# A change to a kernel

A Trainium2 kernel in raw Bass. Each change is traced through the code before it is run; then its result is given, and at the end why.

## The inputs

The reference program's inputs, by name, type and shape:

~~~text
x: float32 [6250, 32]
src: int32 [200000]
dst: int32 [200000]
edge_attr_3: float32 [200000, 3]
edge_weight1: float32 [200000, 1]
L0_gnn_stn1_w: float32 [125, 1, 64]
L0_gnn_stn1_b: float32 [64]
L0_gnn_stn2_w: float32 [125, 64, 64]
L0_gnn_stn2_b: float32 [64]
L0_gnn_stn3_w: float32 [64, 64]
L0_gnn_stn3_b: float32 [64]
L0_gnn_stn4_w: float32 [64, 3]
L0_gnn_stn4_b: float32 [3]
L0_gnn_conv_w: float32 [125, 32, 32]
L0_gnn_conv_b: float32 [32]
L1_gnn_W1: float32 [96, 32]
L1_gnn_b1: float32 [32]
L1_gnn_W2: float32 [32, 32]
L1_gnn_b2: float32 [32]
L1_gnn_W3: float32 [32, 32]
L1_gnn_b3: float32 [32]
L1_gnn_W4: float32 [32, 32]
L1_gnn_b4: float32 [32]
~~~

## The kernel

This version passes the check below. Parts that the changes do not touch are left out, as marked.

~~~python
from contextlib import ExitStack
import numpy as np
import concourse.bass as bass
from concourse import mybir
F32 = mybir.dt.float32
F16 = mybir.dt.float16
BF16 = mybir.dt.bfloat16
I32 = mybir.dt.int32
U32 = mybir.dt.uint32
ALU = mybir.AluOpType
ACT = mybir.ActivationFunctionType
AX = mybir.AxisListType.X
PE, DVE, ACTE, POOL = (mybir.EngineType.PE, mybir.EngineType.DVE, mybir.EngineType.Activation,
                       mybir.EngineType.Pool)
ds = bass.ds
P = 128
N, F, H = 6250, 32, 64
E = 200000
ET = -(-E // (P * 32)) * 32
FULL_E, REST_E = E // ET, E % ET
SRC_SB, DST_SB = 256, 512
SRC_SHIFT, DST_SHIFT = 8, 9
NA, ND = -(-N // SRC_SB), -(-N // DST_SB)
NBUCK = NA * ND
NBLK = ND * DST_SB // P
FULL_BLK, REST = N // P, N % P
KS, K3 = 5, 125
CH = 16
def chunks_for(buckets):
    tiles = (E + (P - 1) * buckets) // P
# ... lines 31 to 37 left out
GSLOT = 16
GT = P // GSLOT
HI = N // 64 + 1
PAD_NODE = HI * 64 - 1
NCK = -(-(-(-(E + GSLOT * N) // GSLOT)) // (2 * P)) * 2
NTS = NCK * CH
ROW_W = 4
INFO_W = 3
# ... lines 46 to 50 left out
STEP = 8
DEEP = 4
ND1 = ND + 1
HB = NBLK // 2
STEPS = ET // STEP
# ... lines 56 to 63 stand in the diff
    def __init__(self, nc):
        self.nc = nc
class NormBuffers:
# ... lines 67 to 71 left out
class Steps:
    def __init__(self, eng, sem, base=0, turns=None):
        self.eng, self.sem, self.base, self.n, self.turns = eng, sem, base, 0, turns
    def add(self, ins):
        ins.then_inc(self.sem, 1)
        self.n += 1
    def wait(self):
        self.eng.wait_ge(self.sem, self.base + self.n)
        if self.turns is not None:
            self.eng.sem_inc(self.turns, 1)
    def do(self, ins):
        self.add(ins)
        self.wait()
# ... lines 85 to 89 left out
def held(pool, name, most):
    reg = pool.alloc_register(name)
    pool.reg_mov(reg, most)
    return pool.snap(reg)
# ... lines 94 to 111 left out
def program(nc, x, src, dst, attr, wt, stn1_w, stn1_b, stn2_w, stn2_b, stn3_w, stn3_b, stn4_w,
            stn4_b, conv_w, conv_b, W1, b1, W2, b2, W3, b3, W4, b4, out):
    root = ExitStack()
    with root:
        g = Program(nc=nc)
        def sb(name, shape, dt=F32, ctx=root):
            return ctx.enter_context(nc.sbuf_tensor(name, shape, dt))
        used = []
        def sem(name):
            used.append(nc.alloc_semaphore(name=name))
            return used[-1]
# ... lines 123 to 128 left out
        g.sb, g.sem = sb, sem
        g.spare = sb("spare", [1, 2 * DEEP])
        def open_sent(pool, sent, at=0):
# ... lines 132 to 137 left out
        g.near_ranked = nc.dram_tensor("near_by_rank", (RANKS, H + F), F32).ap()
        g.local_rows = nc.dram_tensor("local_rows", (2, NQ * P, P), F16).ap()
        g.edge_rows = nc.dram_tensor("edge_rows", (P * ET, EDGE_W), F32).ap()
# ... lines 141 to 147 stand in the diff
        g.near_h = nc.dram_tensor("near_h", (P * NTS, F), F32).ap()
        g.dst_rows = nc.dram_tensor("dst_rows", (NTS, P), F16).ap()
        g.t_rows = nc.dram_tensor("t_rows", (NBLK * P, 4), F32).ap()
        g.iota = sb("iota", [P, DST_SB], I32)
        g.iota16 = sb("iota16", [P, DST_SB], F16)
        g.iotaf = sb("iotaf", [P, DST_SB])
        g.nodecol_i = sb("nodecol_i", [P, NCOL], I32)
        g.nodecol = sb("nodecol", [P, NCOL])
        g.ident = sb("ident", [P, P])
        g.before = sb("before", [P, P], F16)
        g.beforef = sb("beforef", [P, P])
# ... lines 159 to 196 left out
            with ExitStack() as c1:
                second_layer(g, c1, W1, b1, W2, b2, W3, b3, W4, b4, out)
def sort_edges(g, c, x, src, dst, attr, wt):
# ... lines 200 to 212 stand in the diff
    HALF = STEP // 2
# ... lines 214 to 228 stand in the diff
    sbl = lambda n, s, d=F32: g.sb(n, s, d, loads)
# ... lines 230 to 243 stand in the diff
        @block.sync
        def _(sp):
            sp.wait_ge(s_zeroed, 1)
            for buf, flat, done in ((src_i, src, s_src), (dst_i, dst, s_dst)):
                sp.dma_start(buf[0:FULL_E, :],
                             flat[0:FULL_E * ET].rearrange("(p t) -> p t", p=FULL_E)).then_inc(done, 16)
                if REST_E:
                    sp.dma_start(buf[FULL_E:FULL_E + 1, 0:REST_E],
                                 flat[FULL_E * ET:E].rearrange("(o t) -> o t", o=1)).then_inc(done, 16)
            for buf, rows, done in ((attr_in[:, :, :], attr, s_attr), (wt_in[:, :].unsqueeze(2), wt, s_wt)):
                sp.dma_start(buf[0:FULL_E],
                             rows[0:FULL_E * ET, :].rearrange("(p t) k -> p t k", p=FULL_E)).then_inc(done, 16)
                if REST_E:
                    sp.dma_start(buf[FULL_E:FULL_E + 1, 0:REST_E],
                                 rows[FULL_E * ET:E, :].unsqueeze(0)).then_inc(done, 16)
# ... lines 259 to 264 left out
            for k in range(8):
                sp.dma_start(view[:, k * w:(k + 1) * w, :], no_edge[:, :, :]).then_inc(s_fill, 16)
            sp.dma_start(g.ranked[E:RANKS + GSLOT, :].rearrange("(p r) w -> p (r w)", r=GSLOT),
                         g.zero512[0:BLANK_E // GSLOT, 0:GSLOT * ROW_W]).then_inc(s_fill, 16)
            sp.dma_start(g.group_info.rearrange("(p t) w -> p (t w)", p=P),
# ... lines 270 to 275 stand in the diff
        @block.gpsimd
        def _(pool):
            pool.iota(g.iota[:, :], [[1, DST_SB]], 0, 0).then_inc(s_id, 1)
            pool.iota(g.nodecol_i[:, :], [[P, NCOL]], 0, 1).then_inc(s_id, 1)
# ... lines 280 to 291 left out
        def _(act):
            act.wait_ge(s_wt, PARTS * 16)
            act.activation(edge[:, :, 2], wt_in[:, :], ACT.Copy).then_inc(s_copied, 1)
        @block.vector
        def _(dve):
# ... lines 297 to 306 left out
            st.do(dve.tensor_copy(g.iotaf[:, :], g.iota[:, :]))
            st.add(dve.tensor_scalar(g.ident[:, :], g.iotaf[:, 0:P], g.nodecol[:, 0:1], None, ALU.is_equal))
            st.add(dve.tensor_scalar(g.before[:, :], g.iotaf[:, 0:P], g.nodecol[:, 0:1], None, ALU.is_gt))
# ... lines 310 to 332 stand in the diff
            st.do(dve.tensor_scalar(tmp_i[:, :], dst_i[:, :], DST_SHIFT, None, ALU.logical_shift_right))
            st.do(dve.tensor_copy(sd16[:, :], tmp_i[:, :]))
            st.do(dve.tensor_scalar(tmp_i[:, :], dst_i[:, :], DST_SB - 1, None, ALU.bitwise_and))
# ... lines 336 to 343 left out
        def _(pe):
# ... lines 345 to 349 left out
            with pe.Fori(0, STEPS // 2) as i:
                for half in range(2):
                    pe.wait_ge(s_hot, i * 2 + half + 1)
# ... lines 353 to 369 stand in the diff
    count_b, count_a = sbt("count_b", [P, NQ]), sbt("count_a", [P, NQ])
    block_of = sbt("block_of_tile", [P, NQ], I32)
# ... lines 372 to 411 stand in the diff
            st.add(dve.tensor_copy(node[:, :], node_i[:, :]))
            st.do(dve.tensor_scalar(group_i[:, :], degree[:, :], float(GSLOT - 1), None, ALU.add))
# ... lines 414 to 434 left out
            st.add(dve.scalar_tensor_tensor(info[:, :, 1], first[:, :], float(GSLOT), first_e[:, :], ALU.mult,
                                            ALU.subtract))
            st.add(dve.tensor_tensor(info[:, :, 2], first_e[:, :], degree[:, :], ALU.add))
# ... lines 438 to 449 stand in the diff
                dve.sem_inc(s_var, 1)
                dve.wait_ge(s_std, 1)
# ... lines 452 to 462 left out
                                           ALU.mult, ALU.add))
            st.do(dve.tensor_copy(block_of[:, :], count_b[:, :]))
# ... lines 465 to 501 stand in the diff
            sp.wait_ge(s_deg, 1)
            sp.dma_start(g.degrees[0:HI * 64, :].rearrange("(h l) o -> h (l o)", l=64), degree[:, :]).then_inc(s_put, 16)
            sp.wait_ge(s_ends, 1)
            sp.dma_start(g.bucket_ends.rearrange("(a d) -> a d", d=ND), cum_b[:, :]).then_inc(s_ends_in, 16)
# ... lines 506 to 518 stand in the diff
            sp.wait_ge(s_tab_in, 16)
            sp.wait_ge(s_put, 16)
            sp.wait_ge(s_edge_out, 16)
            sp.wait_ge(s_nodes, 32)
# ... lines 523 to 533 stand in the diff
    stage, idx = sb("rank_stage", [P, DEEP, STEP, ROW_W]), sb("rank_idx", [P, DEEP, STEP], U32)
    s_h_put = sem("s_h_rows_put")
    s_row, s_row_free = [sem(f"s_hi_rows{h}") for h in range(2)], sem("s_hi_rows_free")
    s_turned = sem("s_hots_turned")
    s_hots, s_table, s_cnt, s_gat = (sem(n) for n in ("s_hots_s", "s_start_table", "s_counted", "s_places"))
    s_chosen, s_idx, s_idx_b = sem("s_chosen"), sem("s_slot_idx"), sem("s_bucket_idx")
    s_stage, s_sent = sem("s_slot_stage"), [sem(f"s_slots_sent{r}") for r in range(DEEP)]
    s_dve3, s_tick, s_idx_out = sem("s_dve_sc"), sem("s_pool_turns_sc"), sem("s_bucket_idx_out")
# ... lines 542 to 548 left out
    with nc.Block() as block:
        @block.sync
        def _(sp):
            sp.dma_start(g.h1_rows.rearrange("(b p) f -> p b f", p=P)[:, :, H:H + F], g.h[:, :, :]).then_inc(s_h_put, 16)
            with sp.Fori(0, STEPS // 2) as i:
# ... lines 554 to 567 stand in the diff
            sp.wait_ge(s_h_put, 16)
# ... lines 569 to 607 stand in the diff
                st.do(dve.tensor_scalar(high_i[:, :], place_i[:, STEP:2 * STEP], 7, None, ALU.logical_shift_right))
                dve.wait_ge(s_sent[r], i * (STEP * 16) + 16)
                st.add(dve.tensor_copy(idx[:, r, :], place_i[:, 0:STEP]))
                st.do(dve.scalar_tensor_tensor(idx_b[:, ds(k * STEP, STEP)], low_i[:, :], float(NT), high_i[:, :],
# ... lines 612 to 618 stand in the diff
                places(i, r)
            hots(0, 0, 1)
            all_steps(dve, step)
        @block.scalar
        def _(act):
            def step(i, r, follows):
# ... lines 625 to 635 stand in the diff
        @block.tensor
        def _(pe):
            pe.sem_inc(s_gat, 2)
            pe.sem_inc(s_cnt, 1)
            pe.sem_inc(s_chosen, 2)
# ... lines 641 to 662 stand in the diff
                pool.wait_ge(s_stage, k + 1)
                pool.wait_ge(s_idx, k + 1)
                pool.sem_inc(s_tick, 1)
                for q in range(STEP):
                    pool.indirect_dma_start(g.ranked, bass.IndirectOffsetOnAxis(idx[:, r, q:q + 1], 0),
                                            stage[:, r, q, :], None, bounds_check=last_rank,
                                            oob_is_err=False).then_inc(s_sent[r], 16)
# ... lines 670 to 675 stand in the diff
    sb = lambda n, s, d=F32: g.sb(n, s, d, c)
    blocks = [(b * P, min(P, NCK - b * P)) for b in range(-(-NCK // P))]
    NB = len(blocks)
    COL = NB * P + 1
    info_in, by_chunk = sb("info_in", [P, NB, P, INFO_W]), sb("by_chunk", [P, INFO_W, NB, P])
    one_row = sb("ones_row", [P, P])
    highest, earlier = sb("highest", [1, INFO_W, NB * P]), sb("earlier", [1, INFO_W, COL])
# ... lines 683 to 695 left out
    with nc.Block() as block:
        @block.sync
        def _(sp):
            for b, (c0, n) in enumerate(blocks):
                sp.dma_start(info_in[0:n, b, :, :].rearrange("c j w -> c (j w)"),
                             g.group_info[c0 * P:(c0 + n) * P, :].rearrange("(c j) w -> c (j w)", j=P)).then_inc(s_in, 16)
# ... lines 702 to 704 left out
        def _(dve):
# ... lines 706 to 712 left out
            st.wait()
# ... lines 714 to 717 left out
            st.wait()
# ... lines 719 to 724 left out
            st.wait()
# ... lines 726 to 732 left out
            st.wait()
            for b, (c0, n) in enumerate(blocks):
# ... lines 735 to 737 left out
                st.wait()
# ... lines 739 to 746 left out
            st.wait()
# ... lines 748 to 750 left out
            st.wait()
# ... lines 752 to 754 left out
            st.wait()
            for b, (c0, n) in enumerate(blocks):
                st.add(dve.tensor_scalar(by_chunk[0:n, 1, b, :], by_chunk[0:n, 1, b, :], float(E), None, ALU.min))
            st.wait()
# ... lines 759 to 764 left out
            st.wait()
# ... lines 766 to 784 left out
        def _(pe):
# ... lines 786 to 806 left out
            pe.matmul(ptr[:, 1, 0:NCK], g.onesf[:, :], base_f[:, :], start=True, stop=True).then_inc(s_wide, 1)
# ... lines 808 to 831 left out
def set_hats(dve, st, v):
# ... lines 833 to 836 left out
    st.wait()
class Sending:
    def __init__(self, g, c, tag):
        sb = lambda n, s, d=F32: g.sb(f"{tag}_{n}", s, d, c)
        self.rows, self.idx = sb("send_rows", [P, DEEP, STEP, EDGE_W]), sb("send_idx", [P, DEEP, STEP], U32)
# ... lines 842 to 848 left out
    at = total[:, :, :].rearrange("p b f -> p (b f)")[:, ds(block * width, 2 * width)]
    return dve.tensor_tensor(at, at, part, ALU.add)
def first_conv(g, c, stn1_w, stn1_b):
    nc, sem = g.nc, g.sem
    sb = lambda n, s, d=F32: g.sb(n, s, d, c)
# ... lines 854 to 857 left out
    sbl = lambda n, s, d=F32: g.sb(n, s, d, loop_bufs)
# ... lines 859 to 863 left out
    run_idx, s_run_idx = sbl("edge_run_idx", [P, 2], U32), sem("s_edge_run_idx")
# ... lines 865 to 870 left out
    hot = sbl("node_hot", [P, 2, 2 * P])
# ... lines 872 to 878 left out
    s_out, s_hot, s_node, s_added = (sem(n) for n in ("s_group_sums_out", "s_node_hot", "s_node_sums", "s_nodes_added"))
# ... lines 880 to 882 left out
        for half in range(2):
# ... lines 884 to 890 left out
    with ExitStack() as c_ps:
# ... lines 892 to 894 left out
        with nc.Block() as block:
# ... lines 896 to 909 left out
            def _(pool):
                last_run = held(pool, "last_edge_run", (RANKS - GSLOT) * ROW_W)
                def fetch(m):
# ... lines 913 to 917 left out
                    for s in range(2):
                        pool.indirect_dma_start(runs[:, s, :, :].rearrange("p k w -> p (k w)"), None,
                                                rank_runs(g.ranked),
                                                bass.IndirectOffsetOnAxis(run_idx[:, s:s + 1], 0),
                                                bounds_check=last_run, oob_is_err=False).then_inc(s_run, 16)
# ... lines 923 to 983 left out
                def add(k, half):
                    dve.wait_ge(s_node, k + 3)
                    dve.wait_ge(s_added, k + 1)
                    add_nodes(dve, g, pn[:, half, 0:2 * H], total, k, H).then_inc(s_added, 1)
# ... lines 988 to 1004 left out
            def _(act):
                def make_hats(k, half, pair):
# ... lines 1007 to 1020 left out
                    act.activation(hat[:, :, :, 2], away[:, half, :, :], ACT.Relu, bias=offsets[:, 0:1],
                                   scale=-1.0).then_inc(s_hats, 1)
# ... lines 1023 to 1091 left out
    NTR = -(-NTS // P)
    dst_i, part_i, low = sb("slot_dst", [P, NTS], I32), sb("slot_dst_part", [P, NTS], I32), sb("slot_dst_low", [P, NTS])
    rows16 = sb("rows16_dst", [P, 4, P], F16)
# ... lines 1095 to 1097 left out
    s_dve2, s_min, s_exp, s_h1, s_put = sem("s_dve_e"), sem("s_min1"), sem("s_exp1"), sem("s_h1"), sem("s_h1_put")
    with ExitStack() as c_ps:
        pd = c_ps.enter_context(nc.psum_tensor("pd1", [P, 2, 512], F32))
        with nc.Block() as block:
# ... lines 1102 to 1137 left out
            def _(sp):
                rows = g.h1_rows.rearrange("(b p) f -> p b f", p=P)
# ... lines 1140 to 1148 left out
def second_conv(g, c, w_dram):
    nc, sem = g.nc, g.sem
    sb = lambda n, s, d=F32: g.sb(f"c2_{n}", s, d, c)
# ... lines 1152 to 1154 left out
    HALF = CH // 2
    ROUNDS, TR = 4, CH // 4
# ... lines 1157 to 1171 left out
    turned, y = sb("group_out_turned", [P, P]), sb("group_out", [P, width])
    TURNS = EARLY // DEEP
    READY = NSB // 2
    hot = sb("node_hot", [P, 2 * P])
# ... lines 1176 to 1183 left out
    py = c.enter_context(nc.psum_tensor("c2_py", [P, 512], F32))
# ... lines 1185 to 1190 left out
        for half in range(2):
# ... lines 1192 to 1195 left out
        for half in range(2):
# ... lines 1197 to 1200 left out
    with nc.Block() as block:
# ... lines 1202 to 1243 left out
        def _(pool):
            last_node, last_run = held(pool, "last_node_of_h", NBLK * P - 1), held(pool, "last_near_run", (RANKS - GSLOT) * (H + F))
            last_place = held(pool, "last_early_place", P * NT - 1)
            def fetch(n, b, first):
# ... lines 1248 to 1251 left out
                for q in range(CH):
                    pool.indirect_dma_start(near[:, b, q, :], None, g.h1_rows,
                                            bass.IndirectOffsetOnAxis(idx[:, b, q:q + 1], 0),
                                            bounds_check=last_node, oob_is_err=False).then_inc(s_near[b], 16)
            def fetch_runs(m, stored):
# ... lines 1257 to 1263 left out
                for s in range(2):
                    pool.indirect_dma_start(runs[:, s, :, :].rearrange("p k f -> p (k f)").bitcast(I32), None,
                                            rank_runs(g.near_ranked).bitcast(I32),
                                            bass.IndirectOffsetOnAxis(run_idx[:, s:s + 1], 0),
                                            bounds_check=last_run, oob_is_err=False).then_inc(s_run, 16)
# ... lines 1269 to 1339 left out
            def add(k):
                dve.wait_ge(s_node, k + 1)
                dve.wait_ge(s_added, k + 1)
                add_nodes(dve, g, pn[:, 0:2 * width], total, k, width).then_inc(s_added, 1)
# ... lines 1344 to 1447 left out
    nc, sem = g.nc, g.sem
    sb = lambda n, s, d=F32: g.sb(n, s, d, c)
# ... lines 1450 to 1477 left out
    s_w, s_tr, s_hT, s_d3, s_h3 = sem("s_w34"), sem("s_tr2"), sem("s_hT"), sem("s_dense3"), sem("s_h3pre")
    s_dve, s_min, s_exp, s_elu, s_t = sem("s_dve_h"), sem("s_min3"), sem("s_exp3"), sem("s_elu3"), sem("s_t")
    s_ht, s_put = sem("s_ht_rows"), sem("s_ht_put")
# ... lines 1481 to 1549 left out
def third_conv(g, c, x, w_dram):
    nc, sem = g.nc, g.sem
    sb = lambda n, s, d=F32: g.sb(f"c3_{n}", s, d, c)
    sm = lambda n: sem(f"s_c3_{n}")
    KP = P // F
    HALF = CH // 2
    ROUNDS, TR = 4, CH // 4
# ... lines 1557 to 1570 left out
    turned, y = sb("group_out_turned", [P, P]), sb("group_out", [P, F])
    hot = sb("node_hot", [P, 2 * P])
# ... lines 1573 to 1575 left out
    rows = sb("dst_rows_in", [P, 2, CH * P], F16)
    hot_lo = sb("dst_hot", [P, 2, 2, CH * P], BF16)
    hot_hi, num_hi = sb("dst_hot_hi", [P, 2, CH, HB], F16), sb("dst_num_hi", [P, CH, HB], F16)
    chosen, moved = sb("t_chosen", [P, CH, HB, 3]), sb("t_of_dst", [P, CH, 3])
    s_w, s_set, s_dve = sm("w"), sm("set"), sm("dve")
    s_x = sm("x_again")
    s_back, s_row, s_own = ([sm(f"{n}{h}") for h in range(2)] for n in ("near_in", "dst_rows", "own_shifts_sent"))
# ... lines 1583 to 1591 left out
    py = c.enter_context(nc.psum_tensor("c3_py", [P, 512], F32))
# ... lines 1593 to 1600 left out
        for half in range(2):
# ... lines 1602 to 1756 left out
            def add(k):
                dve.wait_ge(s_node, k + 1)
                dve.wait_ge(s_added, k + 1)
                add_nodes(dve, g, pn, total, k, F).then_inc(s_added, 1)
# ... lines 1761 to 1934 left out
    nc, sem = g.nc, g.sem
    sb = lambda n, s, d=F32: g.sb(n, s, d, c)
    bv = sb("conv_bv", [P, F])
    ln = NormBuffers(mean=g.mean, var=g.var, std=g.std, sq=sb("ln_sq2", [P, NBLK, F]))
    s_b, s_dve, s_var, s_std = sem("s_conv_b"), sem("s_dve_l"), sem("s_var2"), sem("s_std2")
# ... lines 1940 to 1961 left out
    nc, sem = g.nc, g.sem
    rows16 = g.sb("rows16", [P, 2, P], F16, c)
    rest = g.sb("h_rest", [P, NBLK, F], F32, c)
    ptr = c.enter_context(nc.psum_tensor("ptr", [P, 2, 512], F32))
    s_edges, s_tr, s_tr16, s_rows_out = sem("s_edges_b"), sem("s_transposed"), sem("s_rows16"), sem("s_rows_out")
    s_dve, s_table = sem("s_dve_parts"), sem("s_tile_blocks_read")
# ... lines 1968 to 2005 left out
def second_layer(g, c, W1, b1, W2, b2, W3, b3, W4, b4, out):
    nc, sem = g.nc, g.sem
    sb = lambda n, s, d=F32: g.sb(n, s, d, c)
    NJD, NJS = DST_SB // P, SRC_SB // P
    SH = CH // 2
    LOOP = NT // SH // 2
    NBS = NA * NJS
    G = 4
# ... lines 2014 to 2024 left out
        rows = sb1("rows3", [P, 2, 2, SH * P], F16)
# ... lines 2026 to 2032 left out
        acc = c_ps.enter_context(nc.psum_tensor("acc_mi_mo", [P, 7 * 512], F32))
# ... lines 2034 to 2038 left out
        pg = c_ps.enter_context(nc.psum_tensor("pg3", [P, 512], F32))
# ... lines 2040 to 2042 left out
        s_row, s_row_free = [sem(f"s_rows3{h}") for h in range(2)], sem("s_rows3_free")
# ... lines 2044 to 2265 left out
    STACK = P // F
# ... lines 2267 to 2270 left out
    s_tr, s_in = sem("s_mlp_tr"), sem("s_mlp_in")
    s_mm, s_act = [sem(f"s_mlp_mm{n}") for n in range(4)], [sem(f"s_mlp_act{n}") for n in range(4)]
    s_back, s_res, s_out = sem("s_mlp_back"), sem("s_mlp_res"), sem("s_out")
# ... lines 2274 to 2385 left out
~~~

## The check

Each version is built for the chip and then run in the instruction-level simulator with its race detector on. The run must end, and the outputs must be finite and agree with the reference within bounds. A version can fail by a data race, a semaphore race, a deadlock, NaN or inf, wrong values, a read of memory that it has not written, or a refusal by the build. The simulator fills memory that was never written with NaN and refuses most reads of bytes that still belong to an earlier tile. The race detector takes semaphore waits and drains, with what follows from them, as order. Queue order serves between TensorE's matmuls and transposes, except in the row-tile case below; on another engine it does not order a compute instruction's write after an earlier compute instruction's read, whatever the distance. It also counts as data races, when nothing orders them, two engines on one PSUM bank and 32-partition quadrant, reads included; two matmuls from different row tiles of one tiling mode into one bank and quadrant; and two Pool instructions in which different Q7 cores both read or both write the same 16 partitions, the cores being counted from each operand's start partition. A wait on an engine's compute instruction covers its earlier compute instructions. Most reads of SBUF or PSUM bytes last written under another tensor's name are refused, padding included.

## Change 1, to the kernel above

~~~diff
--- before.py
+++ after.py
@@ -56,8 +56,8 @@
 EARLY = STEPS // DEEP // 4 * DEEP
 assert (STEPS - EARLY) // DEEP == NCK // DEEP and NCK % DEEP == 0
 FAR = 6.5e7
-ROWS, COLS = HI + NA, 64 + ND1
-assert ROWS <= P
+COLS = 64 + ND1
+assert HI <= P and 1 << SRC_SHIFT == 4 * 64
 EPS = 1e-5
 assert PAD_NODE >> SRC_SHIFT == NA - 1
 class Program:
@@ -141,7 +141,7 @@
         g.edge_idx = nc.dram_tensor("edge_idx", (P * ET,), U32).ap()
         g.bucket_ends = nc.dram_tensor("bucket_ends", (NBUCK,), F32).ap()
         g.tab_b = nc.dram_tensor("tab_b", (NQ * P,), I32).ap()
-        g.hi_rows = nc.dram_tensor("hi_rows", (2, ET, P), F16).ap()
+        g.hi_rows = nc.dram_tensor("hi_rows", (STEPS, P, STEP), F16).ap()
         g.degrees = nc.dram_tensor("degrees", (NBLK * P, 1), F32).ap()
         g.group_info = nc.dram_tensor("group_info", (NCK * P, INFO_W), F32).ap()
         g.h1_rows = nc.dram_tensor("h1_rows", (NBLK * P, H + F), F32).ap()
@@ -200,13 +200,15 @@
     nc, sem = g.nc, g.sem
     sb = lambda n, s, d=F32: g.sb(n, s, d, c)
     hi16, lo = sb("src_hi16", [P, ET], F16), sb("src_lo", [P, ET], F16)
-    sa16, sd16 = sb("src_block16", [P, ET], F16), sb("dst_block16", [P, ET], F16)
+    sd16 = sb("dst_block16", [P, ET], F16)
     row_of = sb("row_of_edge", [P, ET, ROW_W])
     num = sb("num_row", [P, max(HI, 64), STEP], F16)
-    of_s, of_b, row_b, row_no = (sb(n, [P, 1]) for n in ("rows_of_s", "rows_of_b", "row_in_b", "row_number"))
-    pick_b, shift_b = sb("pick_b", [P, NA]), sb("shift_b", [NA, P])
-    hot_row, hot_col = sb("hot_row", [P, 2, ROWS, STEP], F16), sb("hot_col", [P, 2, COLS, STEP], F16)
-    NTR = -(-ET // P)
+    block_i, block_col_i = sb("block_of_row_i", [P, P], I32), sb("block_of_row_col_i", [P, 1], I32)
+    block_f, block_col = sb("block_of_row", [P, P]), sb("block_of_row_col", [P, 1])
+    rows_of, block_of_row, earlier_row = sb("rows_of_block", [HI, NA]), sb("block_of_rows", [NA, HI]), sb("earlier_row", [HI, HI])
+    before_t = sb("before_by_tile", [P, P, STEP], F16)
+    hot_row, hot_col = sb("hot_row", [P, 2, HI, STEP], F16), sb("hot_col", [P, 2, COLS, STEP], F16)
+    first_u, info = sb("first_group_u", [HI, 64], U32), sb("info_s", [HI, 64, INFO_W])
     acc = c.enter_context(nc.psum_tensor("acc_s", [P, 2, 512], F32))
     ptr = c.enter_context(nc.psum_tensor("ptr_s", [P, 2, 512], F32))
     pg = c.enter_context(nc.psum_tensor("pg_s", [P, 2, 2, 512], F32))
@@ -214,15 +216,14 @@
     cells = [(q // HALF, q % HALF * COLS) for q in range(STEP)]
     by_tile = lambda t: t.rearrange("p b (t n) -> p b t n", n=COLS)
     def bucket_cells(eng, k, half):
-        for hot, first, n, of in ((hot_row, 0, HI, hi16), (hot_row, HI, NA, sa16), (hot_col, 0, 64, lo),
-                                  (hot_col, 64, ND1, sd16)):
+        for hot, first, n, of in ((hot_row, 0, HI, hi16), (hot_col, 0, 64, lo), (hot_col, 64, ND1, sd16)):
             last = eng.tensor_tensor(hot[:, half, first:first + n, :],
                                      of[:, ds(k * STEP, STEP)].unsqueeze(1).to_broadcast([P, n, STEP]),
                                      num[:, 0:n, :], ALU.is_equal)
         return last
     def count_up(pe, half):
         for q, (bank, at) in enumerate(cells):
-            last = pe.matmul(acc[0:ROWS, bank, at:at + COLS], hot_row[:, half, :, q], hot_col[:, half, :, q],
+            last = pe.matmul(acc[0:HI, bank, at:at + COLS], hot_row[:, half, :, q], hot_col[:, half, :, q],
                              start=False, stop=True, skip_group_check=True)
         return last
     loads = ExitStack()
@@ -230,14 +231,13 @@
     src_i, dst_i, tmp_i = (sbl(n, [P, ET], I32) for n in ("src_i", "dst_i", "tmp_i"))
     attr_in, wt_in = sbl("attr_in", [P, ET, 3]), sbl("wt_in", [P, ET])
     edge = sbl("edge", [P, ET, EDGE_W])
-    hi, sa = sbl("src_hi", [P, ET]), sbl("src_block", [P, ET])
     no_edge = sbl("no_edge", [P, NT // 8, EDGE_W])
-    rows16 = sbl("rows16_hi", [P, 4, P], F16)
     s_src, s_dst, s_attr, s_wt = sem("s_src_loaded"), sem("s_dst_loaded"), sem("s_attr_loaded"), sem("s_wt_loaded")
     s_nodes, s_id, s_zeroed, s_blank = sem("s_node_loads"), sem("s_iota"), sem("s_zeroed"), sem("s_blank")
     s_pool, s_dve, s_fill = sem("s_pool_a"), sem("s_dve_a"), sem("s_fill")
     s_hot, s_free, s_cells, s_rows = sem("s_hot_sa"), sem("s_hot_sa_free"), sem("s_cells"), sem("s_row_of_edge")
     s_copied, s_edge_out = sem("s_wt_copied"), sem("s_edge_rows_out")
+    s_hi, s_hi_out = sem("s_src_hi"), sem("s_hi_rows_out")
     PARTS = 1 + (REST_E > 0)
     FILLS = 16 * (8 + 1 + 2)
     with nc.Block() as block:
@@ -270,6 +270,10 @@
                          g.zero512[:, 0:NCK * INFO_W]).then_inc(s_fill, 16)
             sp.dma_start(g.degrees.rearrange("(p t) o -> p (t o)", p=P),
                          g.zero512[:, 0:NBLK]).then_inc(s_fill, 16)
+            sp.wait_ge(s_hi, 1)
+            with nc.allow_non_contiguous_dma(reason="eight tiles of a lane at a time"):
+                sp.dma_start(g.hi_rows.rearrange("s p t -> p s t"),
+                             hi16[:, :].rearrange("p (s t) -> p s t", t=STEP)).then_inc(s_hi_out, 16)
             sp.wait_ge(s_copied, 1)
             sp.wait_ge(s_cells, 1)
             sp.dma_start(g.edge_rows.rearrange("(p t) w -> p t w", p=P), edge[:, :, :]).then_inc(s_edge_out, 16)
@@ -310,23 +314,21 @@
             st.add(dve.tensor_scalar(g.beforef[:, :], g.iotaf[:, 0:P], g.nodecol[:, 0:1], None, ALU.is_gt))
             st.add(dve.tensor_scalar(g.negcol[:, :], g.nodecol[:, 0:1], -1.0, None, ALU.mult))
             st.add(dve.tensor_copy(num[:, :, :], g.iota16[:, 0:max(HI, 64)].unsqueeze(2).to_broadcast([P, max(HI, 64), STEP])))
-            st.add(dve.tensor_scalar(of_s[:, :], g.nodecol[:, 0:1], float(HI), None, ALU.is_lt))
-            st.add(dve.tensor_scalar(of_b[:, :], g.nodecol[:, 0:1], float(HI), None, ALU.is_ge))
-            st.add(dve.tensor_scalar(row_b[:, :], g.nodecol[:, 0:1], -float(HI), None, ALU.add))
-            st.wait()
-            st.do(dve.scalar_tensor_tensor(row_no[:, :], of_b[:, :], -float(HI), g.nodecol[:, 0:1], ALU.mult, ALU.add))
-            st.add(dve.tensor_scalar(pick_b[:, :], g.iotaf[:, 0:NA], row_b[:, :], None, ALU.is_equal))
-            st.add(dve.tensor_scalar(shift_b[:, :], g.iotaf[0:NA, 0:P], float(HI), g.nodecol[0:NA, 0:1],
-                                     ALU.subtract, ALU.is_equal))
+            st.add(dve.tensor_copy(before_t[:, :, :], g.before[:, :].unsqueeze(2).to_broadcast([P, P, STEP])))
+            st.add(dve.tensor_scalar(block_i[:, :], g.iota[:, 0:P], SRC_SHIFT - 6, None, ALU.logical_shift_right))
+            st.do(dve.tensor_scalar(block_col_i[:, :], g.nodecol_i[:, 0:1], SRC_SHIFT - 6, None, ALU.logical_shift_right))
+            st.add(dve.tensor_copy(block_f[:, :], block_i[:, :]))
+            st.do(dve.tensor_copy(block_col[:, :], block_col_i[:, :]))
+            st.add(dve.tensor_scalar(rows_of[:, :], g.iotaf[0:HI, 0:NA], block_col[0:HI, :], None, ALU.is_equal))
+            st.add(dve.tensor_scalar(block_of_row[:, :], block_f[0:NA, 0:HI], g.nodecol[0:NA, 0:1], None, ALU.is_equal))
+            st.do(dve.tensor_scalar(earlier_row[:, :], block_f[0:HI, 0:HI], block_col[0:HI, :], None, ALU.is_equal))
+            st.add(dve.tensor_tensor(earlier_row[:, :], earlier_row[:, :], g.beforef[0:HI, 0:HI], ALU.mult))
             dve.wait_ge(s_src, PARTS * 16)
             st.do(dve.tensor_scalar(tmp_i[:, :], src_i[:, :], 63, None, ALU.bitwise_and))
             st.do(dve.tensor_copy(lo[:, :], tmp_i[:, :]))
             st.do(dve.tensor_scalar(tmp_i[:, :], src_i[:, :], 6, None, ALU.logical_shift_right))
-            st.add(dve.tensor_copy(hi16[:, :], tmp_i[:, :]))
-            st.do(dve.tensor_copy(hi[:, :], tmp_i[:, :]))
-            st.do(dve.tensor_scalar(tmp_i[:, :], src_i[:, :], SRC_SHIFT, None, ALU.logical_shift_right))
-            st.add(dve.tensor_copy(sa16[:, :], tmp_i[:, :]))
-            st.do(dve.tensor_copy(sa[:, :], tmp_i[:, :]))
+            st.do(dve.tensor_copy(hi16[:, :], tmp_i[:, :]))
+            dve.sem_inc(s_hi, 1)
             st.do(dve.tensor_scalar(tmp_i[:, :], src_i[:, :], SRC_SB - 1, None, ALU.bitwise_and))
             st.do(dve.tensor_copy(edge[:, :, 0], tmp_i[:, :]))
             dve.wait_ge(s_dst, PARTS * 16)
@@ -353,17 +355,16 @@
                     count_up(pe, half).then_inc(s_free, 1)
     tab = ExitStack()
     sbt = lambda n, s, d=F32: g.sb(n, s, d, tab)
-    tot = sbt("tot_s", [HI, STEP, 64])
+    tot = sbt("tot_s", [HI, STEP, COLS])
     node_i = sbt("node_i", [HI, 64], I32)
     node, beyond = sbt("node_s", [HI, 64]), sbt("beyond", [HI, 64])
     degree, groups, cum = sbt("degree", [HI, 64]), sbt("groups", [HI, 64]), sbt("cum_s", [HI, 64])
     ones, group_i = sbt("ones_s", [HI, 64]), sbt("group_i", [HI, 64], I32)
     first = sbt("first_group", [HI, 64])
-    first_u = sbt("first_group_u", [HI, 64], U32)
-    cum_e, first_e, info = sbt("cum_edges", [HI, 64]), sbt("first_rank", [HI, 64]), sbt("info_s", [HI, 64, INFO_W])
+    cum_e, first_e = sbt("cum_edges", [HI, 64]), sbt("first_rank", [HI, 64])
     higher = sbt("higher", [HI, 3])
-    tot_b, start_b = sbt("tot_b", [NA, STEP, ND1]), sbt("start_b", [NA, STEP, COLS])
-    tot_all, start_all = sbt("tot_all", [ROWS, STEP, ND1]), sbt("start_all", [HI, STEP, COLS])
+    tot_row, block_start = sbt("tot_of_row", [HI, ND]), sbt("block_start", [NA, ND])
+    start_all = sbt("start_all", [HI, STEP, COLS])
     tiles, tiles_i = sbt("bucket_tiles", [NA, ND]), sbt("bucket_tiles_i", [NA, ND], I32)
     cum_b = sbt("row_ends", [NA, ND])
     ends, hit = sbt("all_ends", [P, NBUCK]), sbt("past_end", [P, NBUCK + NA])
@@ -372,40 +373,27 @@
     ln = NormBuffers(mean=g.mean, var=g.var, std=g.std, sq=sbt("ln_sq", [P, NBLK, F]))
     s_dve2, s_node, s_tot, s_pre, s_first = (sem(n) for n in ("s_dve_sb", "s_node_i", "s_row_totals", "s_row_starts",
                                                               "s_first_group"))
-    s_deg, s_scat, s_tick0, s_put = sem("s_degrees"), sem("s_group_node_sent"), sem("s_pool_turns_sb"), sem("s_degrees_put")
+    s_deg, s_scat, s_put = sem("s_degrees"), sem("s_group_info_scattered"), sem("s_degrees_put")
     s_init, s_ends, s_ends_in, s_tab, s_tab_in = (sem(n) for n in ("s_starts_in", "s_bucket_ends", "s_bucket_ends_in",
                                                                    "s_tile_blocks", "s_tile_blocks_in"))
-    s_var, s_std, s_all, s_tot_b = sem("s_var"), sem("s_std"), sem("s_counts_out"), sem("s_bucket_counts")
-    s_tr, s_tr16, s_out = sem("s_hi_turned"), sem("s_hi_rows16"), [sem(f"s_hi_rows_out{n}") for n in range(4)]
+    s_var, s_std, s_all, s_tot_b = sem("s_var"), sem("s_std"), sem("s_counts_of_rows"), sem("s_bucket_counts")
+    s_block, s_row_start = sem("s_block_starts"), sem("s_bucket_row_starts")
     with nc.Block() as block:
         @block.gpsimd
         def _(pool):
             pool.iota(node_i[:, :], [[1, 64]], 0, 64).then_inc(s_node, 1)
-            pool.wait_ge(s_first, 1)
-            pool.wait_ge(s_fill, FILLS)
-            pool.sem_inc(s_tick0, 1)
-            last_group = held(pool, "last_group", NCK * P - 1)
-            for q in range(64):
-                pool.indirect_dma_start(g.group_info, bass.IndirectOffsetOnAxis(first_u[:, q:q + 1], 0),
-                                        info[:, q, :], None, bounds_check=last_group,
-                                        oob_is_err=False).then_inc(s_scat, 16)
-            pool.wait_ge(s_scat, 64 * 16)
         @block.vector
         def _(dve):
             st = Steps(dve, s_dve2)
             st.add(dve.memset(ones[:, :], 1.0))
-            st.add(dve.memset(start_all[:, :, 64:COLS], 0.0))
-            st.add(dve.memset(start_b[:, :, 0:64], 0.0))
-            st.add(dve.memset(start_b[:, :, 64 + ND:COLS], FAR))
-            st.do(dve.tensor_copy(tot_all[:, :, :].rearrange("p (b t) n -> p b t n", b=2),
-                                  by_tile(acc[0:ROWS, :, 0:HALF * COLS])[:, :, :, 64:COLS]))
+            st.add(dve.memset(start_all[:, :, 64 + ND:COLS], FAR))
+            st.do(dve.tensor_copy(tot[:, :, :].rearrange("p (b t) n -> p b t n", b=2),
+                                  by_tile(acc[0:HI, :, 0:HALF * COLS])))
+            st.do(dve.tensor_reduce(tot_row[:, :], tot[:, :, 64:64 + ND].rearrange("p c n -> p n c"), AX, ALU.add))
             dve.sem_inc(s_all, 1)
-            st.add(dve.tensor_copy(tot[:, :, :].rearrange("p (b t) n -> p b t n", b=2),
-                                   by_tile(acc[0:HI, :, 0:HALF * COLS])[:, :, :, 0:64]))
+            st.add(dve.tensor_reduce(degree[:, :], tot[:, :, 0:64].rearrange("p c n -> p n c"), AX, ALU.add))
             dve.wait_ge(s_tot_b, 1)
-            st.do(dve.tensor_copy(tot_b[:, :, :], pg[0:NA, 0, 0, 0:STEP * ND1].rearrange("p (c n) -> p c n", n=ND1)))
-            st.add(dve.tensor_reduce(tiles[:, :], tot_b[:, :, 0:ND].rearrange("p c n -> p n c"), AX, ALU.add))
-            st.do(dve.tensor_reduce(degree[:, :], tot[:, :, :].rearrange("p c n -> p n c"), AX, ALU.add))
+            st.do(dve.tensor_copy(tiles[:, :], pg[0:NA, 0, 0, 0:ND]))
             dve.sem_inc(s_deg, 1)
             dve.wait_ge(s_node, 1)
             st.add(dve.tensor_scalar(tiles_i[:, :], tiles[:, :], float(P - 1), None, ALU.add))
@@ -438,12 +426,14 @@
             st.do(dve.tensor_tensor(first_u[:, :], first[:, :], beyond[:, :], ALU.add))
             dve.sem_inc(s_first, 1)
             dve.sem_inc(s_ends, 1)
-            st.add(dve.tensor_scalar(start_b[:, 0, 64:64 + ND], tiles[:, :], float(P), None, ALU.mult))
+            st.add(dve.tensor_scalar(block_start[:, :], tiles[:, :], float(P), None, ALU.mult))
             st.do(dve.tensor_tensor(start_all[:, 0, 0:64], first_e[:, :], beyond[:, :], ALU.add))
+            dve.sem_inc(s_block, 1)
+            dve.wait_ge(s_row_start, 1)
+            st.do(dve.tensor_copy(start_all[:, 0, 64:64 + ND], pg[0:HI, 1, 1, 0:ND]))
             for ch in range(1, STEP):
-                st.add(dve.tensor_tensor(start_b[:, ch, 64:64 + ND], start_b[:, ch - 1, 64:64 + ND],
-                                         tot_b[:, ch - 1, 0:ND], ALU.add))
-                st.do(dve.tensor_tensor(start_all[:, ch, 0:64], start_all[:, ch - 1, 0:64], tot[:, ch - 1, :], ALU.add))
+                st.do(dve.tensor_tensor(start_all[:, ch, 0:64 + ND], start_all[:, ch - 1, 0:64 + ND],
+                                        tot[:, ch - 1, 0:64 + ND], ALU.add))
             dve.sem_inc(s_init, 1)
             dve.wait_ge(s_nodes, 32)
             def root():
@@ -465,37 +455,25 @@
             dve.sem_inc(s_tab, 1)
         @block.scalar
         def _(act):
-            for m in range(2 * NTR):
-                n = min(P, ET - m // 2 * P)
-                act.wait_ge(s_tr, m + 1)
-                if m >= 4:
-                    act.wait_ge(s_out[m % 4], m // 4 * 16)
-                act.activation(rows16[0:n, m % 4, :], ptr[0:n, m % 2, 0:P], ACT.Copy).then_inc(s_tr16, 1)
             act.wait_ge(s_var, 1)
             act.activation(g.std[:, :], g.var[:, :], ACT.Sqrt).then_inc(s_std, 1)
         @block.tensor
         def _(pe):
             pe.wait_ge(s_all, 1)
-            pe.matmul(pg[0:NA, 0, 0, 0:STEP * ND1], pick_b[0:ROWS, :], tot_all[:, :, :].rearrange("p c n -> p (c n)"),
-                      start=True, stop=True).then_inc(s_tot_b, 1)
+            pe.matmul(pg[0:NA, 0, 0, 0:ND], rows_of[:, :], tot_row[:, :], start=True, stop=True).then_inc(s_tot_b, 1)
             pe.wait_ge(s_tot, 1)
             pe.matmul(pg[0:HI, 1, 0, 0:1], g.beforef[0:HI, 0:HI], cum[:, 63:64], start=True, stop=True)
             pe.matmul(pg[0:HI, 1, 0, 1:2], g.beforef[0:NA, 0:HI], cum_b[:, ND - 1:ND], start=True, stop=True)
             pe.matmul(pg[0:HI, 1, 0, 2:3], g.beforef[0:HI, 0:HI], cum_e[:, 63:64], start=True,
                       stop=True).then_inc(s_pre, 1)
-            for m in range(2 * NTR):
-                n = min(P, ET - m // 2 * P)
-                block_or_hi = (hi, sa)[m % 2]
-                if m >= 2:
-                    pe.wait_ge(s_tr16, m - 1)
-                pe.transpose(ptr[0:n, m % 2, 0:P], block_or_hi[:, m // 2 * P:m // 2 * P + n],
-                             g.ident[:, :]).then_inc(s_tr, 1)
+            pe.wait_ge(s_block, 1)
+            pe.matmul(pg[0:HI, 1, 1, 0:ND], block_of_row[:, :], block_start[:, :], start=True, stop=False)
+            pe.matmul(pg[0:HI, 1, 1, 0:ND], earlier_row[:, :], tot_row[:, :], start=False, stop=True).then_inc(s_row_start, 1)
             pe.wait_ge(s_init, 1)
             for bank in range(2):
-                of_bank = lambda t: t[:, bank * HALF:(bank + 1) * HALF, :].rearrange("p c n -> p (c n)")
-                pe.matmul(acc[0:ROWS, bank, 0:HALF * COLS], g.ident[0:HI, 0:ROWS], of_bank(start_all), start=True,
-                          stop=False)
-                pe.matmul(acc[0:ROWS, bank, 0:HALF * COLS], shift_b[:, 0:ROWS], of_bank(start_b), start=False, stop=True)
+                pe.matmul(acc[0:HI, bank, 0:HALF * COLS], g.ident[0:HI, 0:HI],
+                          start_all[:, bank * HALF:(bank + 1) * HALF, :].rearrange("p c n -> p (c n)"),
+                          start=True, stop=True)
         @block.sync
         def _(sp):
             sp.wait_ge(s_fill, FILLS)
@@ -506,13 +484,7 @@
             sp.wait_ge(s_ends_in, 16)
             sp.dma_start(ends[:, :], g.bucket_ends.rearrange("(o n) -> o n", o=1)
                          .to_broadcast([P, NBUCK])).then_inc(s_ends_in, 16)
-            for m in range(2 * NTR):
-                n = min(P, ET - m // 2 * P)
-                sp.wait_ge(s_tr16, m + 1)
-                sp.dma_start(g.hi_rows[m % 2, m // 2 * P:m // 2 * P + n, :],
-                             rows16[0:n, m % 4, :]).then_inc(s_out[m % 4], 16)
-            for m in range(4):
-                sp.wait_ge(s_out[m], -(-(2 * NTR - m) // 4) * 16)
+            sp.wait_ge(s_hi_out, 16)
             sp.wait_ge(s_tab, 1)
             with nc.allow_non_contiguous_dma(reason="small tables"):
                 sp.dma_start(g.tab_b.rearrange("(q p) -> p q", p=P), block_of[:, :]).then_inc(s_tab_in, 16)
@@ -523,11 +495,11 @@
     tab.close()
     loads.close()
     idx_b = sb("bucket_idx", [P, ET], U32)
-    rows = sb("hi_rows_in", [P, 2, 2, STEP * P], F16)
-    rows_both, turned = sb("rows_both", [P, 2, STEP * P], F16), sb("hot_turned", [P, 2, STEP * P])
-    same, same_b = sb("same_hi", [P, 2, STEP, P], F16), sb("same_a", [P, 2, STEP, P], F16)
+    rows = sb("hi_rows_in", [P, 2, P, STEP], F16)
+    turned = sb("hot_turned", [HI, 2, P, STEP])
+    same = sb("same_hi", [P, 2, P, STEP], F16)
     table = sb("start_table", [P, 2, 2, HALF * COLS])
-    chosen, chosen_b = sb("chosen", [P, 64, STEP]), sb("chosen_b", [P, ND1, STEP])
+    chosen = sb("chosen", [P, COLS, STEP])
     place = sb("place_s", [P, 2 * STEP])
     place_i = sb("place_si", [P, 2 * STEP], I32)
     low_i, high_i = sb("low_si", [P, STEP], I32), sb("high_si", [P, STEP], I32)
@@ -554,14 +526,8 @@
                 for half in range(2):
                     k = i * 2 + half
                     sp.wait_ge(s_row_free, k + 1)
-                    for kind in range(2):
-                        sp.dma_start(rows[:, half, kind, :],
-                                     g.hi_rows[kind:kind + 1, ds(k * STEP, STEP), :].rearrange("o t e -> o (t e)")
-                                     .to_broadcast([P, STEP * P])).then_inc(s_row[half], 16)
-                    for kind, first, n in ((0, 0, HI), (1, HI, NA)):
-                        sp.dma_start(rows_both[first:first + n, half, :],
-                                     g.hi_rows[kind:kind + 1, ds(k * STEP, STEP), :].rearrange("o t e -> o (t e)")
-                                     .to_broadcast([n, STEP * P])).then_inc(s_row[half], 16)
+                    sp.dma_start(rows[:, half, :, :], g.hi_rows[ds(k, 1), :, :].to_broadcast([P, P, STEP])
+                                 ).then_inc(s_row[half], 16)
             sp.wait_ge(s_idx_b, STEPS)
             sp.dma_start(g.edge_idx.rearrange("(p t) -> p t", p=P), idx_b[:, :]).then_inc(s_idx_out, 16)
             sp.wait_ge(s_idx_out, 16)
@@ -569,39 +535,32 @@
         @block.vector
         def _(dve):
             dve.sem_inc(s_row_free, 2)
-            def alike(out, of, column, k):
-                return dve.tensor_tensor(out, of.rearrange("p (t e) -> p t e", t=STEP),
-                                         column[:, ds(k * STEP, STEP)].unsqueeze(2).to_broadcast([P, STEP, P]),
-                                         ALU.is_equal)
-            def earlier(both):
-                return dve.tensor_tensor(both, both, g.before[:, :].unsqueeze(1).to_broadcast([P, STEP, P]), ALU.mult)
             def hots(k, half, filled):
-                st = Steps(dve, s_hots, k * 3)
-                dve.wait_ge(s_row[half], filled * 64)
+                st = Steps(dve, s_hots, k * 2)
+                dve.wait_ge(s_row[half], filled * 16)
                 dve.wait_ge(s_gat, k + 1)
-                dve.tensor_scalar(turned[0:ROWS, half, :], rows_both[0:ROWS, half, :], row_no[0:ROWS, :], None,
+                dve.tensor_scalar(turned[:, half, :, :], rows[0:HI, half, :, :], g.nodecol[0:HI, 0:1], None,
                                   ALU.is_equal).then_inc(s_turned, 1)
-                st.add(alike(same[:, half, :, :], rows[:, half, 0, :], hi16, k))
-                st.add(alike(same_b[:, half, :, :], rows[:, half, 1, :], sa16, k))
+                st.add(dve.tensor_tensor(same[:, half, :, :], rows[:, half, :, :],
+                                         hi16[:, ds(k * STEP, STEP)].unsqueeze(1).to_broadcast([P, P, STEP]),
+                                         ALU.is_equal))
                 bucket_cells(dve, k, half)
                 st.wait()
                 dve.sem_inc(s_row_free, 1)
-                earlier(same[:, half, :, :])
-                st.add(earlier(same_b[:, half, :, :]))
-                assert st.n == 3
+                st.add(dve.tensor_tensor(same[:, half, :, :], same[:, half, :, :], before_t[:, :, :], ALU.mult))
+                assert st.n == 2
             def places(i, r):
                 k, half = i * DEEP + r, r % 2
-                st = Steps(dve, s_dve3, k * 9)
+                st = Steps(dve, s_dve3, k * 8)
                 dve.wait_ge(s_gat, k + 3)
-                for out, first, n in ((chosen, 0, 64), (chosen_b, 64, ND1)):
-                    st.add(dve.tensor_tensor(
-                        out[:, :, :].rearrange("p n (b t) -> p n b t", b=2),
-                        by_tile(pg[:, half, :, 0:HALF * COLS])[:, :, :, first:first + n].rearrange("p b t n -> p n b t"),
-                        hot_col[:, half, first:first + n, :].rearrange("p n (b t) -> p n b t", b=2), ALU.mult))
+                st.add(dve.tensor_tensor(
+                    chosen[:, :, :].rearrange("p n (b t) -> p n b t", b=2),
+                    by_tile(pg[:, half, :, 0:HALF * COLS]).rearrange("p b t n -> p n b t"),
+                    hot_col[:, half, :, :].rearrange("p n (b t) -> p n b t", b=2), ALU.mult))
                 st.wait()
                 dve.sem_inc(s_chosen, 1)
-                st.add(dve.tensor_reduce(place[:, 0:STEP], chosen[:, :, :].rearrange("p n t -> p t n"), AX, ALU.add))
-                st.do(dve.tensor_reduce(place[:, STEP:2 * STEP], chosen_b[:, :, :].rearrange("p n t -> p t n"), AX,
+                st.add(dve.tensor_reduce(place[:, 0:STEP], chosen[:, 0:64, :].rearrange("p n t -> p t n"), AX, ALU.add))
+                st.do(dve.tensor_reduce(place[:, STEP:2 * STEP], chosen[:, 64:COLS, :].rearrange("p n t -> p t n"), AX,
                                         ALU.add))
                 st.do(dve.tensor_copy(place_i[:, :], place[:, :]))
                 st.add(dve.tensor_scalar(low_i[:, :], place_i[:, STEP:2 * STEP], P - 1, None, ALU.bitwise_and))
@@ -612,7 +571,7 @@
                                                ALU.mult, ALU.add))
                 dve.sem_inc(s_idx, 1)
                 dve.sem_inc(s_idx_b, 1)
-                assert st.n == 9
+                assert st.n == 8
             def step(i, r, follows):
                 if follows:
                     hots(i * DEEP + (r + 1), (r + 1) % 2, i * (DEEP // 2) + ((r + 1) // 2 + 1))
@@ -625,11 +584,7 @@
                 k, half = i * DEEP + r, r % 2
                 act.wait_ge(s_cnt, k + 1)
                 act.wait_ge(s_gat, k + 1)
-                for first, n, kept in ((0, 64, of_s), (64, ND1, of_b)):
-                    last = act.activation(by_tile(table[0:ROWS, half, :, :])[:, :, :, first:first + n],
-                                          by_tile(acc[0:ROWS, :, 0:HALF * COLS])[:, :, :, first:first + n], ACT.Copy,
-                                          scale=kept[0:ROWS, :])
-                last.then_inc(s_table, 1)
+                act.activation(table[0:HI, half, :, :], acc[0:HI, :, 0:HALF * COLS], ACT.Copy).then_inc(s_table, 1)
                 act.wait_ge(s_sent[r], i * (STEP * 16) + 16)
                 act.activation(stage[:, r, :, :], row_of[:, ds(k * STEP, STEP), :], ACT.Copy).then_inc(s_stage, 1)
             all_steps(act, step)
@@ -641,22 +596,25 @@
             def step(i, r, follows):
                 k, half = i * DEEP + r, r % 2
                 pe.wait_ge(s_table, k + 1)
-                pe.wait_ge(s_hots, k * 3 + 3)
+                pe.wait_ge(s_hots, k * 2 + 2)
                 count_up(pe, half).then_inc(s_cnt, 1)
                 pe.wait_ge(s_turned, k + 1)
                 pe.wait_ge(s_chosen, k + 1)
                 for q, (bank, at) in enumerate(cells):
-                    pe.matmul(pg[:, half, bank, at:at + COLS], turned[0:ROWS, half, q * P:(q + 1) * P],
-                              table[0:ROWS, half, bank, at:at + COLS], start=True, stop=False)
-                    pe.matmul(pg[:, half, bank, at:at + 64], same[:, half, q, :], hot_col[:, half, 0:64, q],
-                              start=False, stop=False)
-                    last = pe.matmul(pg[:, half, bank, at + 64:at + COLS], same_b[:, half, q, :],
-                                     hot_col[:, half, 64:COLS, q], start=False, stop=True)
+                    pe.matmul(pg[:, half, bank, at:at + COLS], turned[:, half, :, q],
+                              table[0:HI, half, bank, at:at + COLS], start=True, stop=False)
+                    last = pe.matmul(pg[:, half, bank, at:at + COLS], same[:, half, :, q], hot_col[:, half, :, q],
+                                     start=False, stop=True)
                 last.then_inc(s_gat, 1)
             all_steps(pe, step)
         @block.gpsimd
         def _(pool):
             g.open_sent(pool, s_sent)
+            last_group = held(pool, "last_group", NCK * P - 1)
+            for q in range(64):
+                pool.indirect_dma_start(g.group_info, bass.IndirectOffsetOnAxis(first_u[:, q:q + 1], 0),
+                                        info[:, q, :], None, bounds_check=last_group,
+                                        oob_is_err=False).then_inc(s_scat, 16)
             last_rank = held(pool, "last_rank", E - 1)
             def step(i, r, follows):
                 k = i * DEEP + r
@@ -670,6 +628,7 @@
             all_steps(pool, step)
             for r in range(DEEP):
                 pool.wait_ge(s_sent[r], LOOP * STEP * 16 + 16)
+            pool.wait_ge(s_scat, 64 * 16)
     group_tables(g, c, ptr)
 def group_tables(g, c, ptr):
     nc, sem = g.nc, g.sem
~~~

### Trace

1. The hunks in order.
 - Constants: `ROWS` goes, `COLS = 64 + ND1` stays, and an assert on `HI` is added.
 - `g.hi_rows` becomes `(STEPS, P, STEP)`.
 - Buffers: `sa16`, `of_s`, `of_b`, `row_no`, `pick_b` and `shift_b` go. `block_i`, `block_f`, `block_col_i`, `block_col`, `rows_of`, `block_of_row`, `earlier_row` and `before_t` come. `first_u` and `info` move from `tab` to `c`.
 - `bucket_cells` and `count_up` use `HI` rows.
 - `hi`, `sa` and `rows16` go; `s_hi` and `s_hi_out` come.
 - SP gets a store of `hi16`.
 - The DVE set-up builds the new tables.
 - Block two gets new totals, two matmuls into `pg[.., 1, 1, ..]`, `s_block` and `s_row_start`; the transposes and the scatter leave it.
 - Block three gets one row load per step, one `same`, one `chosen`, counts of 2 and 8, and the scatter on Pool.

2. Numbers. ET = 1568, STEPS = 196, HI = 98, NA = 25, ND = 13, ND1 = 14, COLS = 78, HALF*COLS = 312. The assert gives 98 <= 128 and 256 == 256. A bank holds 512 fp32, so 312 fits.

3. Is bucket order still a valid permutation? The start of (row h, block d) is to be the bucket's start plus the counts of earlier rows in h's block. `rows_of[h,a]` is `iotaf == block_col`, that is a == h>>2, so `pg[0:NA,0,0,0:ND]` sums `tot_row` per block. `block_of_row[a,h]` is h>>2 == a, so the first new matmul gives `block_start[h>>2, d]`. `earlier_row[h',h]` is "same block" times `beforef` (h > h'). For h = 6 the sum takes h' = 4 and 5; for h = 97 it takes 96. The two matmuls use start=True and then start=False over the same 13 columns, so the second adds. The arithmetic closes.

4. Is all of `start_all` written before PE reads it? Column 77 is filled with `FAR` for every channel, 0:64 and 64:77 of channel 0 are written separately, and channels 1..7 write 0:77, each with `st.do`. `s_init` follows. FAR columns are not increased per channel, as before, and padding still goes far out of bounds.

5. Can block two deadlock? PE takes `s_all`, `s_tot`, `s_block`, `s_init`. DVE gives `s_all`, waits `s_tot_b`, later gives `s_block`, waits `s_row_start`, then gives `s_init`. The order agrees. `s_first` now has no waiter. `pg` bank (1,1) is read by DVE only after `s_row_start`, so no bank is shared unordered.

6. The store of `hi16`. `st.do(dve.tensor_copy(hi16...))` waits, then `dve.sem_inc(s_hi, 1)`; SP waits `s_hi`. The view `s p t -> p s t` moves 196 runs of 16 bytes per partition: 128*196/16 = 1568 per engine, below the 65,535 that the Trainium skill's DMA page allows. Block two waits `s_hi_out` 16, so block three reads finished rows.

7. Block three, k = 0, 1, 2 and 195. One DMA per step gives 16, and `filled * 16` matches. `s_row_free` starts at 2; SP's wait is k+1. DVE increments it after `st.wait()` on `same`, which also covers the earlier `turned`. Per step `s_hots` takes two adds: k = 0 ends at 2 and k = 195 at 392, PE's `k * 2 + 2`. `bucket_cells` precedes the second add, so it is covered. `places` adds chosen, two reduces, the copy, low, high, idx, idx_b: 8, base `k * 8`. `hots(k)` waits `s_gat` k+1, with a start of 2, so step k-2 has finished reading that half.

8. Operands. `turned[:, half, :, q]` is 98 x 128 with step 8, and `table[0:HI, ...]` matches K = 98. `same[:, half, :, q]` meets `hot_col[:, half, :, q]`, 128 x 78. The `chosen` product has one PSUM input. `activation(table[0:HI...], acc[0:HI...])` is 98 x 2 x 312 on both sides. All are legal shapes.

9. The scatter. `first_u` and `info` live in `c` and are written in block two, and the block boundary lies between. SP's `s_fill` wait is in block two. Pool waits `s_scat` 1024 before `group_tables`. The removed `s_tick0` and `s_tr*` waits leave no printed waiter.

10. Set-up on DVE: who writes the operands of the new tables, and is each waited for? `block_f` and `block_col` follow the `do` of `block_col_i`, which covers `block_i` too. `earlier_row` is done with `st.do` before its in-place product. `before_t` is different. The printed order is:
 `st.do(... g.iotaf ...)`, `st.add(... g.ident ...)`, `st.add(dve.tensor_scalar(g.before[:, :], ...))`, `st.add(... g.beforef ...)`, `st.add(... g.negcol ...)`, `st.add(... num ...)`, then `st.add(dve.tensor_copy(before_t[:, :, :], g.before[:, :]...))`.
 The line numbers join at 309 and 310, so nothing is hidden between them. `add` only increments; it does not wait. The last wait before the read is that of `iotaf`, which comes before the write of `g.before`. The next is in `st.do(... block_col_i ...)`, after the read has been issued. The old code put `st.wait()` before it used `of_b` and `row_b`; that wait was removed with them.

11. Does queue order close it? The Trainium skill's VectorE page says the drain does not make a same-engine read after a write safe, but also that one intervening DVE op removed the staleness measured. Three ops lie between here, so the data is probably right. The check, however, takes waits and drains as order, and there is neither between write and read. Its stated exemption is for TensorE. A tolerance by distance for read after write is neither granted nor excluded in its words.

12. Remaining risk. Left-out lines could still name `ROWS`, `hi` or `sa16`; that cannot be told. SBUF in block three shrinks (`rows_both`, `same_b` and half of `rows` go), so space is not in question.

13. Weighing. Semaphore counts, shapes and arithmetic close. The unwaited read of `g.before` by the `before_t` copy is met early in block one on every schedule, and no printed line orders it. The forecast is a data race on `g.before` between two DVE instructions; the alternative is a pass if distance on the queue is accepted.

Verdict before the run: it fails with a data race (chance of passing: 40 in 100).

### Result

The version failed with a data race.

~~~text
RaceCondition: Single-core race (core 0)
READ(before) without proper synchronization with prior op WRITE(before) which is DVE instruction #10, but this READ is only synchronized with DVE instructions through #8.
Prior Instruction I-115 : DVE TensorScalarPtr out=[dt.float16@before_set:[[128, 128], [1, 128]]] in=[dt.float32@iotaf_set:[[512, 128], [1, 128]], dt.float32@nodecol_set:[[15, 128], [1, 1]]] op0=AluOpType.is_gt reverse0=False op1=AluOpType.bypass reverse1=False apply_transpose=False is_tensor_scalar_addr=False is_scalar_tensor_tensor=False is_tensor_tensor_scan=False negate_second_output=False  update:S[s_dve_a]++1
Current Instruction I-119 : DVE TensorCopy out=[dt.float16@before_by_tile_set:[[1024, 128], [1, 1024]]] in=[dt.float16@before_set:[[128, 128], [1, 128], [0, 8]]]  update:S[s_dve_a]++1
~~~

## Trying a fix

Step 10 found it. The WRITE, I-115, is DVE #10, the `is_gt` into `g.before`; the READ, I-119, is the `before_t` copy, synchronized only through #8. That fits the `iotaf` `st.do`, with `ident` as #9. The copy must follow a wait, and the `block_col_i` `st.do` already supplies one.

~~~diff
--- before.py
+++ after.py
@@ -315,7 +315,7 @@
             st.add(dve.tensor_scalar(g.negcol[:, :], g.nodecol[:, 0:1], -1.0, None, ALU.mult))
             st.add(dve.tensor_copy(num[:, :, :], g.iota16[:, 0:max(HI, 64)].unsqueeze(2).to_broadcast([P, max(HI, 64), STEP])))
-            st.add(dve.tensor_copy(before_t[:, :, :], g.before[:, :].unsqueeze(2).to_broadcast([P, P, STEP])))
             st.add(dve.tensor_scalar(block_i[:, :], g.iota[:, 0:P], SRC_SHIFT - 6, None, ALU.logical_shift_right))
             st.do(dve.tensor_scalar(block_col_i[:, :], g.nodecol_i[:, 0:1], SRC_SHIFT - 6, None, ALU.logical_shift_right))
+            st.add(dve.tensor_copy(before_t[:, :, :], g.before[:, :].unsqueeze(2).to_broadcast([P, P, STEP])))
             st.add(dve.tensor_copy(block_f[:, :], block_i[:, :]))
             st.do(dve.tensor_copy(block_col[:, :], block_col_i[:, :]))
~~~

The `st.do` of `block_col_i` waits for all earlier adds, `g.before` included, so the moved copy reads finished data. The number of adds and waits is unchanged, and the `block_col` `st.do` covers the copy itself. The `beforef` read comes after both waits. No space is added. The remaining risk is a fault in block two or three that the early stop hid; the printed counts and orders there close. Chance of passing: 80 in 100.

The patched version passed the check.

The pass confirms that the race is gone and that the check finds no fault behind it in blocks two and three; no run on a chip is shown. The move cures the fault with a wait that the code already had, adds no wait, and gives up no part of the change. The `before_t` copy only takes a later place in the DVE queue.

## Why change 1 failed

The rule comes from the check: waits and drains count as order, and queue order serves between TensorE's matmuls and transposes, except in the row-tile case, not between these two DVE instructions. Before the change, `st.wait()` after `row_b` covered the `g.before` write; it went with those lines.

On a chip, the Trainium skill's VectorE page says that the drain does not make such a read safe, but one intervening DVE op removed the staleness measured. Three lie between here, so on that evidence only the checker objects; this pair was not run on a chip.

The trace in hindsight. The forecast of a data race was right, and step 10, which decided it, holds. The result settles step 11's open doubt: three intervening DVE instructions do not excuse an unwaited read after a write in this check. Step 12's doubt about left-out lines naming `ROWS`, `hi` or `sa16` is settled by the patched version, which passes with those names gone. The pass also bears out the counts and shapes of steps 7 and 8. No second fault showed.

To carry over. When an edit adds a reader on DVE, above all where it also removes a `st.wait()`, find the last wait before that reader and check that it covers the write of each operand; in this check a few DVE instructions in between do not replace it.
